# A change to a kernel

A Trainium2 kernel in raw Bass. Each change is traced through the code before it is run; then its result is given, and at the end why.

## The inputs

From the reference program:

~~~python
kernel_name = 'mk_early_fusion_d1_tok_img1024_r4_94a5b7'
~~~

The reference program's inputs, by name, type and shape:

~~~text
x: float32 [64, 3, 96, 96]
txt: float32 [64, 77, 256]
L0_tok_W: float32 [256, 768]
L0_tok_b: float32 [256]
L0_tok_cls_token: float32 [1, 1, 256]
L0_tok_pos_enc: float32 [1, 37, 256]
L0_attn_Wq: float32 [256, 256]
L0_attn_bq: float32 [256]
L0_attn_Wk: float32 [256, 256]
L0_attn_bk: float32 [256]
L0_attn_Wv: float32 [256, 256]
L0_attn_bv: float32 [256]
L0_attn_Wo: float32 [256, 256]
L0_attn_bo: float32 [256]
L0_ffn_gate_w: float32 [8, 256]
L0_ffn_w_gate: float32 [8, 128, 256]
L0_ffn_w_up: float32 [8, 128, 256]
L0_ffn_w_down: float32 [8, 256, 128]
~~~

## The kernel

This version passes the check below. Parts that the changes do not touch are left out, as marked.

~~~python
from contextlib import ExitStack
import numpy as np
import concourse.bass as bass
from concourse import mybir
F32 = mybir.dt.float32
F32R = mybir.dt.float32r
BF16 = mybir.dt.bfloat16
I32 = mybir.dt.int32
U32 = mybir.dt.uint32
ALU = mybir.AluOpType
ACT = mybir.ActivationFunctionType
AX_X = mybir.AxisListType.X
P = 128
# ... lines 14 to 19 left out
TOKENS = IMAGES * TOK
# ... lines 21 to 30 left out
EXPERTS = 8
INNER = 128
REGION = TOKENS + P
# ... lines 34 to 40 left out
TILES = (TOKENS + EXPERTS * (P - 1)) // P
NO_TOKEN = 1 << 20
EARLY_PAIRS = 23
EARLY_TILES = 32
LATE_TILES = TILES - EARLY_TILES
ENDS_W = 2 * EXPERTS + 1
assert EARLY_TILES <= (EARLY_PAIRS * 2 * TOK - EXPERTS * (P - 1)) // P and EARLY_TILES == LATE_TILES
# ... lines 48 to 55 left out
SLOT_W = EARLY_TILES * EXPERTS + EARLY_TILES
# ... lines 57 to 59 left out
RANK_AT, EARLY_AT = KC * KVW, 320
# ... lines 61 to 68 left out
class Turn:
# ... lines 70 to 78 left out
    def within(self, count):
        return not self.fixed or 0 <= self.n < count
# ... lines 81 to 86 left out
def build(nc, x, txt, w_tok, pos, wq, bq, wkgv, wo, wo_rows, bias, drop, bias_kv, bo_col, wgu_in, wdown_in, ids, consts, slots, out):
    scratch = nc.dram_tensor("sorted_rows", (EXPERTS * REGION + P, ROW), F32, kind="Internal").ap()
    with ExitStack() as ctx:
# ... lines 90 to 95 left out
        def sem(name):
            return ctx.enter_context(nc.semaphore(name))
# ... lines 98 to 103 left out
        slots_s = sb("slots_s", [1, SLOT_W])
# ... lines 105 to 118 left out
        for name, (height, width) in CONSTS.items():
            con[name] = con_s[0:height, at:at + width]
            at += width
# ... lines 122 to 136 left out
        early_f = sb("early_f", [EXPERTS, 3])
        held_i = sb("held_i", [EXPERTS, 2], I32)
        tiles_f = sb("tiles_f", [EXPERTS, 2])
        ends = sb("ends", [1, 2, ENDS_W])
        tail_at = sb("tail_at", [1, EXPERTS], I32)
        past = sb("past", [1, EARLY_TILES, EXPERTS])
        past_n = sb("past_n", [1, EARLY_TILES, EXPERTS])
        slot_e = sb("slot_e", [1, EARLY_TILES])
        slot_s = sb("slot_s", [1, EARLY_TILES])
        slot_r = sb("slot_r", [1, EARLY_TILES])
        slot_r2 = sb("slot_r2", [1, EARLY_TILES])
        slot_row = sb("slot_row", [1, TILES], I32)
        slot_expert = sb("slot_expert", [1, TILES], I32)
# ... lines 150 to 184 left out
            first = sb("first", [TOK, 2], at=room)
# ... lines 186 to 222 left out
        early_held, early_ends = b_att[0:EXPERTS, 0, EARLY_AT:EARLY_AT + 1], b_att[0:1, 0, EARLY_AT:EARLY_AT + ENDS_W]
        early_before = b_att[0:EXPERTS, 0, EARLY_AT + 32:EARLY_AT + 33]
# ... lines 225 to 243 left out
        posb_ready = sem("posb_ready")
        weight_hi = sem("weight_hi")
        s_posb = sem("s_posb")
        w_hi = sem("w_hi")
        w_lo = sem("w_lo")
        weight_step = sem("weight_step")
        x_loaded = [sem(f"x_loaded{k}") for k in range(4)]
        x_hi_ready = sem("x_hi_ready")
        x_lo_ready = sem("x_lo_ready")
        unit_done = sem("unit_done")
        patches_ready = sem("patches_ready")
        patch_in = [sem(f"patch_in{k}") for k in range(len(ROW_SETS))]
        s_in = [sem(f"s_in{k}") for k in range(2)]
        stats1_done = sem("stats1_done")
        mv1_ready = sem("mv1_ready")
        rstd1_step = sem("rstd1_step")
        xn_ready = sem("xn_ready")
        turn_done = sem("turn_done")
        xnT_hi_ready = sem("xnT_hi_ready")
        xnT_lo_ready = sem("xnT_lo_ready")
        q_done = sem("q_done")
        q_parts = sem("q_parts")
        q_ready = sem("q_ready")
        kvp_done = sem("kvp_done")
        kv_parts = sem("kv_parts")
        k_ready = sem("k_ready")
        v_ready = sem("v_ready")
        room_ready = sem("room_ready")
        kvm_done = sem("kvm_done")
        kv_ready = sem("kv_ready")
        apply_done = sem("apply_done")
        den_done = sem("den_done")
        z_done = sem("z_done")
        attn_ready = sem("attn_ready")
        turn_attn_done = sem("turn_attn_done")
        attnT_hi_ready = sem("attnT_hi_ready")
        attnT_lo_ready = sem("attnT_lo_ready")
        wo_done = sem("wo_done")
        h2_ready = sem("h2_ready")
        stats2_done = sem("stats2_done")
        mv2_ready = sem("mv2_ready")
        rstd2_step = sem("rstd2_step")
        gate_step = sem("gate_step")
        gate_pe = sem("gate_pe")
        kg_done = sem("kg_done")
        bias_step = sem("bias_step")
        dropped = sem("dropped")
        s_bias = sem("s_bias")
        bo_gate_ready = sem("bo_gate_ready")
        gate_part_ready = sem("gate_part_ready")
        bias_row_done = sem("bias_row_done")
        bias_row_ready = sem("bias_row_ready")
        bias_seeded = sem("bias_seeded")
        logits_ready = sem("logits_ready")
        top_ready = sem("top_ready")
        top_n_ready = sem("top_n_ready")
        ranked_ready = sem("ranked_ready")
        first_ready = sem("first_ready")
        chosen_ready = sem("chosen_ready")
        so_far_ready = sem("so_far_ready")
        tanh_ready = sem("tanh_ready")
        rank_done = sem("rank_done")
        place_ready = sem("place_ready")
        field_step = sem("field_step")
        scattered = [sem(f"scattered{k}") for k in range(4)]
        table_pe = sem("table_pe")
        table_step = sem("table_step")
        table_ready = sem("table_ready")
        tail_zeroed = sem("tail_zeroed")
        row_loaded = [sem(f"row_loaded{k}") for k in range(4)]
        centred_ready = sem("centred_ready")
        turn_x_done = sem("turn_x_done")
        xsT_ready = sem("xsT_ready")
        gu_done = sem("gu_done")
        silu_ready = sem("silu_ready")
        act_ready = sem("act_ready")
        turn_a_done = sem("turn_a_done")
        actT_ready = sem("actT_ready")
        down_done = sem("down_done")
        result_ready = sem("result_ready")
# ... lines 324 to 329 stand in the diff
        EXPERT_LOAD = 16
        STEPS_B = range(3, DUOS + 1)
        GU_STEPS, DOWN_STEPS = (8, 9, 11, 12, 14, 15, 17, 18), (22, 24)
        def ahead(eng, value):
            return value if isinstance(value, int) else eng.to_reg(value)
        def straight(steps, step):
            for i in steps:
                step(Turn(0, i))
        def zero_tails(eng, experts):
            eng.wait_ge(table_ready, 1)
            tail = [eng.alloc_register(f"tail{e}") for e in experts]
            eng.reg_load(tail, tail_at[0:1, experts[0]:experts[-1] + 1])
            for register in tail:
                at = eng.snap(register, min_val=0, max_val=EXPERTS * REGION - P)
                eng.dma_start(scratch[bass.ds(at, P), :], tail_rows[:]).then_inc(tail_zeroed, 16)
        def units(eng, unit, order):
            for what in order:
                if what == "steady":
                    with eng.Fori(1, PT // 4) as m:
                        for c in range(4):
                            unit(Turn(m, c))
                elif isinstance(what, int):
                    unit(Turn(0, what))
                else:
                    what()
        def row_pieces(pairs):
            pieces = []
            for image in range(2 * pairs[0], 2 * pairs[-1] + 2):
                first, end = image * PATCHES, (image + 1) * PATCHES
                for t in range(first // P, (end - 1) // P + 1):
                    pieces.append((image, t, max(first, t * P), min(end, (t + 1) * P)))
            return pieces
        def pos_bank(n):
            return (b_w[:, 0, :], b_w[:, 1, :], b_t[:, :], b_v[:, :], b_kg[:, 1, :])[n]
        def patch_bank(t):
            bank = (b_att, b_kg)[(t.c // 2) % 2]
            return bank[:, t.c % 2, 0:D]
        block = ctx.enter_context(nc.Block())
        @block.sync
        def _(sp):
            def load_unit(u):
                k = u.slot(4)
                if u.had(4):
                    sp.wait_ge(x_lo_ready, u.upto(4))
                sp.dma_start(x_in[:, k * X_UNIT:(k + 1) * X_UNIT], x[bass.ds(u.n, 1)]).then_inc(x_loaded[k], 16)
            def load_text(n):
                p = Turn(0, n)
                if p.had(2):
                    sp.wait_ge(mv1_ready, p.upto(2))
                sp.dma_start(rows_all[CLS_AT + 1:TOK, 2 * n:2 * n + 2, 0:D],
                             txt[:, 2 * n:2 * n + 2]).then_inc(s_in[p.slot(2)], 16)
            def patch_rows(k):
                for image, t, first, end in row_pieces(ROW_SETS[k]):
                    at = first - image * PATCHES
                    sp.wait_ge(patches_ready, t + 1)
                    sp.dma_start(rows_all[at:at + end - first, image, 0:D],
                                 patch_out[first - t * P:end - t * P, t]).then_inc(patch_in[k], 16)
            def load_expert(e):
                sp.dma_start(wgu[:, e], wgu_in[:, e * KC * 2 * INNER:(e + 1) * KC * 2 * INNER]
                             .rearrange("p (k d) -> p k d", k=KC)).then_inc(s_expert_w, 16)
            def load_down(n):
                if n == 0:
                    for k in range(len(ROW_SETS)):
                        sp.wait_ge(patch_in[k], 16 * len(row_pieces(ROW_SETS[k])))
                half = slice(n * EXPERTS // 2, (n + 1) * EXPERTS // 2)
                sp.dma_start(wdown[:, half], wdown_in.rearrange("p (e d) -> p e d", e=EXPERTS)[:, half]).then_inc(s_down_w, 16)
            def cls_rows(n):
                half = slice(n * IMAGES // 2, (n + 1) * IMAGES // 2)
                sp.dma_start(rows_all[CLS_AT:CLS_AT + 1, half, 0:D],
                             cls_row[:].rearrange("p (a d) -> p a d", a=1).to_broadcast([1, IMAGES // 2, D])
                             ).then_inc(s_cls_rows, 16)
            W_HALF = FC // 2 * D
            sp.dma_start(pos_s[:], pos).then_inc(s_pos, 16)
            sp.dma_start(w_tok_raw[:, 0:W_HALF], w_tok[:, 0:W_HALF]).then_inc(s_tokw, 16)
            load_unit(Turn(0, 0))
            sp.dma_start(w_tok_raw[:, W_HALF:], w_tok[:, W_HALF:]).then_inc(s_tokw2, 16)
            load_unit(Turn(0, 1))
            for n in (2, 3):
                load_unit(Turn(0, n))
            sp.dma_start(con_s[:], consts).then_inc(s_const, 16)
            sp.dma_start(ids_s[:], ids).then_inc(s_const, 16)
            sp.dma_start(slots_s[:], slots).then_inc(s_const, 16)
# ... lines 412 to 461 left out
            def load_tile(t):
# ... lines 463 to 465 left out
                if k == 0:
                    sp.reg_load(start, slot_row[0:1, t.n:t.n + 4])
                at = sp.snap(start[k], min_val=0, max_val=EXPERTS * REGION)
                sp.dma_start(rows_all[:, t.n, :], scratch[bass.ds(at, P), :]).then_inc(row_loaded[m % 4], 16)
            sp.wait_ge(s_prep, 1)
            sp.dma_start(scratch[EXPERTS * REGION:EXPERTS * REGION + P, :], tail_rows[:]).then_inc(tail_zeroed, 16)
            sp.wait_ge(early_ready, 1)
            sp.wait_ge(h2_ready, EARLY_TILES // 2)
            for k in range(4):
                sp.wait_ge(scattered[k], 2 * 16 * len(range(k, EARLY_PAIRS, 4)))
            for n in range(EARLY_TILES):
                load_tile(Turn(0, n, 1))
            zero_tails(sp, range(EXPERTS))
            sp.wait_ge(table_ready, 2)
            sp.wait_ge(tail_zeroed, 16 * (EXPERTS + 1))
            for k in range(4):
                sp.wait_ge(scattered[k], 2 * 16 * PAIRS // 4)
            sp.wait_ge(h2_ready, PAIRS)
            for n in range(EARLY_TILES, TILES):
                load_tile(Turn(0, n, 1))
            for k in range(RESULT_RING):
                sp.wait_ge(stored[k], 16 * TILES // RESULT_RING)
        @block.gpsimd
        def _(pool):
            G = nc.gpsimd
            def rstd1_of(p):
                k = p % 8
                pool.wait_ge(s_prep, 1)
                pool.wait_ge(mv1_ready, p + 1)
                if p >= 1:
                    pool.wait_ge(rstd1_step, 5 * p)
                if p >= 8:
                    pool.wait_ge(logits_ready, p - 7)
                G.tensor_scalar(ve1[:, 0, :], mv1[:, p % 2, :, 1], LN_EPS, None, ALU.add).then_inc(rstd1_step, 1)
                G.tensor_scalar(ve1[:, 1, :], mv1[:, p % 2, :, 0], -1.0, None, ALU.mult).then_inc(rstd1_step, 1)
                pool.wait_ge(rstd1_step, 5 * p + 2)
                G.tensor_tensor(rstd1[:, k, :], ve1[:, 0, :], half_neg[0:TOK, :], ALU.pow).then_inc(rstd1_step, 1)
                pool.wait_ge(rstd1_step, 5 * p + 3)
                G.tensor_tensor(shift1[:, k, :], ve1[:, 1, :], rstd1[:, k, :], ALU.mult).then_inc(rstd1_step, 1)
                G.tensor_tensor(spread1[:, k, :], ve1[:, 0, :], rstd1[:, k, :], ALU.mult).then_inc(rstd1_step, 1)
            def rstd2_of(p):
                k = p % 4
                pool.wait_ge(mv2_ready, p + 1)
                if p >= 1:
                    pool.wait_ge(rstd2_step, 5 * p)
                if p >= 1:
                    pool.wait_ge(top_n_ready, p)
                if p >= 4:
                    pool.wait_ge(centred_ready, p - 3)
                G.tensor_scalar(ve2[:], mv2[:, k, :, 1], LN_EPS, None, ALU.add).then_inc(rstd2_step, 1)
                G.tensor_scalar(mean_neg[:, k, :], mv2[:, k, :, 0], -1.0, None, ALU.mult).then_inc(rstd2_step, 1)
                pool.wait_ge(rstd2_step, 5 * p + 1)
                G.tensor_tensor(rstd2[:, k, :], ve2[:], half_neg[0:TOK, :], ALU.pow).then_inc(rstd2_step, 1)
                pool.wait_ge(rstd2_step, 5 * p + 3)
                G.tensor_copy(rows[:, k, :, MEAN], mv2[:, k, :, 0]).then_inc(rstd2_step, 1)
                pool.wait_ge(rstd1_step, 5 * p + 5)
                G.tensor_tensor(ratio[:], spread1[:, p % 8, :], rstd2[:, k, :], ALU.mult).then_inc(rstd2_step, 1)
            def top_value(p):
                pool.wait_ge(top_ready, p + 1)
                pool.wait_ge(rstd2_step, 5 * p + 5)
                if p >= 2:
                    pool.wait_ge(tanh_ready, p - 1)
                G.tensor_tensor(top_n[:, p % 2, :], top[:, p % 2, :], ratio[:], ALU.mult).then_inc(top_n_ready, 1)
            def count_chosen(p):
                pool.wait_ge(chosen_ready, p + 1)
                if p >= 1:
                    pool.wait_ge(rank_done, p)
                    pool.wait_ge(so_far_ready, p)
                G.tensor_tensor(so_far[0:TOK, (p + 1) % 2], so_far[0:TOK, p % 2], chosen[:, p % 2],
                                ALU.add).then_inc(so_far_ready, 1)
            def scatter(p):
                k = p % 4
                pool.wait_ge(tanh_ready, p + 1)
                pool.wait_ge(centred_ready, p + 1)
                G.tensor_scalar(route_w[:], tanh_top[:, p % 2, :], 1.0, 0.5, ALU.add, ALU.mult).then_inc(field_step, 1)
                G.tensor_copy(rows[:, k, :, ID].bitcast(I32), ids_s[:, 2 * p:2 * p + 2]).then_inc(field_step, 1)
                pool.wait_ge(field_step, 4 * p + 1)
                G.tensor_tensor(rows[:, k, :, GAIN], route_w[:], rstd2[:, k, :], ALU.mult).then_inc(field_step, 1)
                pool.wait_ge(place_ready, p + 1)
                G.tensor_copy(place[:, k, :], place_f[:, k, :]).then_inc(field_step, 1)
                pool.wait_ge(field_step, 4 * p + 4)
                for b in range(2):
                    G.indirect_dma_start(
# ... lines 549 to 554 stand in the diff
                if 0 <= i - 4:
                    scatter(i - 4)
                if 0 <= i + 2 < PAIRS:
                    rstd1_of(i + 2)
# ... lines 559 to 564 stand in the diff
                done[0] += 1
                pool.wait_ge(bias_step, done[0])
            def bias_parts(columns):
                for r, first in enumerate(BIAS_ROWS):
                    below = slice(first, BIAS_R)
                    whole, part = bias_s[below, columns], bias_bf[below, columns]
                    bias_link(G.tensor_copy(part, whole))
                    if r < 2:
                        rest = slice(BIAS_ROWS[r + 1], BIAS_R)
                        bias_link(G.tensor_tensor(bias_s[rest, columns], bias_s[rest, columns], bias_bf[rest, columns], ALU.subtract))
            def drop_first(weights, columns):
                width = columns.stop - columns.start
                return G.tensor_tensor(weights, weights, drop_s[:, columns].rearrange("p (k w) -> p k w", k=1).to_broadcast([P, KC, width]),
                                       ALU.subtract)
            bias_link(G.memset(bias_s[:], 0.0))
            bias_link(G.memset(bias_bf[BIAS_ROWS[1]:], 0.0))
            pool.wait_ge(s_bias, 16 * len(BIAS_ROWS))
            bias_parts(slice(0, D))
            pool.wait_ge(s_weights, 16 * WEIGHT_DMAS)
            drop_first(wkgv_k[:, :, D:KGW], slice(D, KGW)).then_inc(dropped, 1)
            drop_first(wkgv_k[:, :, 0:D], slice(0, D)).then_inc(dropped, 1)
            drop_first(wkgv_k[:, :, KGW:], slice(KGW, KGW + D)).then_inc(dropped, 1)
            pool.wait_ge(dropped, 2)
            G.tensor_scalar(wkgv_k[0:1, 0, 0:D], bias_kv_s[:, 0:D], 1.0, None, ALU.add).then_inc(dropped, 1)
            pool.wait_ge(dropped, 4)
            G.tensor_copy(wkgv_k[0:1, 0, KGW:], bias_kv_s[:, D:]).then_inc(dropped, 1)
            drop_first(wq_k, slice(KGW + D, DROP_W)).then_inc(dropped, 1)
            pool.wait_ge(bo_gate_ready, 1)
            bias_parts(slice(D, KGW))
            step(-2)
            step(-1)
            pool.wait_ge(s_const, 16 * CONST_DMAS)
            pool.wait_ge(s_posb, 2)
            pool.wait_ge(patches_ready, PT)
            for i in range(PAIRS + 1):
                step(i)
            count_chosen(PAIRS - 2)
            scatter(PAIRS - 3)
            rstd2_of(PAIRS - 2)
            top_value(PAIRS - 2)
            scatter(PAIRS - 2)
            count_chosen(PAIRS - 1)
            rstd2_of(PAIRS - 1)
            top_value(PAIRS - 1)
            scatter(PAIRS - 1)
            def duo_step(j):
                if (j - 1).within(DUOS):
                    m = j - 1
                    pool.wait_ge(result_ready, m.upto())
                    for t in tiles_of(m):
                        k = t.slot(RESULT_RING)
                        G.indirect_dma_start(
                            out=out, out_offset=bass.IndirectOffsetOnAxis(ap=rows_all[:, t.n, ID:ID + 1].bitcast(I32), axis=0),
                            in_=result[:, k, :], in_offset=None,
                            bounds_check=TOKENS - 1, oob_is_err=False).then_inc(stored[k], 16)
            straight(range(1, DUOS + 1), duo_step)
        @block.scalar
        def _(act):
            S = nc.scalar
            def unit(u):
                k = u.slot(4)
                act.wait_ge(x_loaded[k], 16 * u.rounds(4))
                if u.had(X_RING):
                    act.wait_ge(unit_done, u.upto(X_RING))
                S.copy(xp_hi[:, u.slot(X_RING)].rearrange("p f n -> p (f n)"), x_in[:, k * X_UNIT:(k + 1) * X_UNIT]).then_inc(x_hi_ready, 1)
            def turned(bank=b_t):
                return bank[:, 0:4 * TOK].rearrange("p (k t) -> p k t", k=KC)
            def attention_high(p):
                act.wait_ge(turn_attn_done, p + 1)
                if p >= 1:
                    act.wait_ge(wo_done, p)
                S.copy(attnT_hi[:], turned(turn_attn_bank(p))).then_inc(attnT_hi_ready, 1)
            def bias_row():
                act.wait_ge(bias_row_done, 1)
                S.copy(bias_rows[:], b_w[0:TOK, 0, 0:KGW]).then_inc(bias_row_ready, 1)
            def seed_bias(p):
                act.wait_ge(bias_row_ready, 1)
                act.wait_ge(q_parts, p + 2)
                S.copy(b_w[0:TOK, :, 0:KGW], bias_rows[:].rearrange("p (b w) -> p b w", b=1).to_broadcast([TOK, 2, KGW])).then_inc(bias_seeded, 1)
            def tanh(p):
# ... lines 645 to 796 left out
        def _(dve):
# ... lines 798 to 828 left out
            def patches_out(t):
# ... lines 830 to 832 left out
                V.tensor_tensor(patch_out[:, t.n], patch_bank(t), posb[:, t.n % POS_TILES], ALU.add).then_inc(patches_ready, 1)
# ... lines 834 to 850 left out
            def stats_1(p):
                for k, pairs in enumerate(ROW_SETS):
# ... lines 853 to 868 left out
            def masked(p):
# ... lines 870 to 872 left out
                V.tensor_tensor(kv_sb[:], b_kv.rearrange("p a (j w) -> p a j w", j=1).to_broadcast([P, 2 * KC, PARTS, KVP]),
                                mask.rearrange("p (a j w) -> p a j w", a=1, j=PARTS).to_broadcast([P, 2 * KC, PARTS, KVP]),
                                ALU.mult).then_inc(kv_ready, 1)
            def queries(p):
# ... lines 877 to 879 left out
                V.scalar_tensor_tensor(qT[:], q_exp[:], 1.0, q_relu[:], ALU.min, ALU.add).then_inc(q_ready, 1)
            def keys(p):
                dve.wait_ge(kv_parts, p + 1)
                if p >= 1:
                    dve.wait_ge(kvm_done, p)
                V.scalar_tensor_tensor(k_sb[:], k_exp[:], 1.0, b_kg[0:TOK, :, 0:D], ALU.min, ALU.max).then_inc(k_ready, 1)
            def residual(p):
                dve.wait_ge(wo_done, p + 1)
                if p >= 4:
                    dve.wait_ge(scattered[p % 4], 32 * (p // 4))
                V.tensor_tensor(rows[:, p % 4, :, 0:D], out_banks(p)[0:TOK, :, 0:D],
                                rows_all[0:TOK, 2 * p:2 * p + 2, 0:D], ALU.add).then_inc(h2_ready, 1)
            def gate_logits(p):
                dve.wait_ge(wo_done, p + 1)
                dve.wait_ge(gate_part_ready, p + 1)
                for b in range(2):
                    last = V.scalar_tensor_tensor(logits[:, p % 2, b, :], out_banks(p)[0:TOK, b, D:KGW], rstd1[:, p % 8, b:b + 1],
                                                  gate_part[:, p % 4, b, :], ALU.mult, ALU.add)
                last.then_inc(logits_ready, 1)
            def stats_2(p):
                dve.wait_ge(h2_ready, p + 1)
                if p >= 4:
                    dve.wait_ge(rstd2_step, 5 * (p - 3))
                stats(lambda b: rows[:, p % 4, b, 0:D], stats2, mv2[:, p % 4], stats2_done, mv2_ready, p)
            def attention(p):
                dve.wait_ge(den_done, p + 1)
                V.reciprocal(z[:], den[:]).then_inc(z_done, 1)
                dve.wait_ge(z_done, p + 1)
                dve.wait_ge(apply_done, p + 1)
                if p >= 1:
                    dve.wait_ge(turn_attn_done, p)
                pieces = b_att[0:TOK, :, 0:KC * KVW].rearrange("p b (a w) -> p b a w", w=KVP)
                for b in range(2):
                    last = V.tensor_tensor(
                        attn[:, b, :].rearrange("p (a h e) -> p a h e", a=PARTS * KC, h=HPC // PARTS),
                        pieces[:, b, :, 0:PART].rearrange("p a (h e) -> p a h e", h=HPC // PARTS),
                        z[:, b, :].rearrange("p (a h o) -> p a h o", a=PARTS * KC, o=1).to_broadcast([TOK, PARTS * KC, HPC // PARTS, DH]),
                        ALU.mult)
                last.then_inc(attn_ready, 1)
            def route(p):
                dve.wait_ge(logits_ready, p + 1)
                if p >= 2:
                    dve.wait_ge(top_n_ready, p - 1)
                V.tensor_reduce(top[:, p % 2, :], logits[:, p % 2], AX_X, ALU.max).then_inc(top_ready, 1)
                dve.wait_ge(top_ready, p + 1)
                for b in range(2):
                    last = V.scalar_tensor_tensor(ranked[:, b, :], logits[:, p % 2, b, :], top[:, p % 2, b:b + 1],
                                                  con["c_weight8"], ALU.is_equal, ALU.mult)
                last.then_inc(ranked_ready, 1)
                dve.wait_ge(ranked_ready, p + 1)
                V.tensor_reduce(first[:], ranked[:], AX_X, ALU.max).then_inc(first_ready, 1)
                dve.wait_ge(first_ready, p + 1)
                if p >= 2:
                    dve.wait_ge(so_far_ready, p - 1)
                    dve.wait_ge(rank_done, p - 1)
                V.tensor_tensor(chosen[:, p % 2], ranked[:],
                                first[:].rearrange("p (b a) -> p b a", a=1).to_broadcast([TOK, 2, EXPERTS]),
                                ALU.is_equal).then_inc(chosen_ready, 1)
            def places(p):
                dve.wait_ge(rank_done, p + 1)
                if p < PAIRS - 3:
                    dve.wait_ge(kvm_done, p + 4)
                else:
                    dve.wait_ge(place_ready, p)
                if p == PAIRS - 2:
                    dve.wait_ge(wo_done, PAIRS)
                for b in range(2):
                    last = V.tensor_tensor_reduce(place_e[:, b, :], rank_bank(p)[:, b * EXPERTS:(b + 1) * EXPERTS],
                                                  chosen[:, p % 2, b, :], 1.0, 0.0, ALU.mult, ALU.add,
                                                  place_f[:, p % 4, b:b + 1])
                last.then_inc(place_ready, 1)
            def early_link(ins, count):
                ins.then_inc(early_chain, 1)
                dve.wait_ge(early_chain, count)
            def early_count():
                dve.wait_ge(early_pe, 1)
                dve.wait_ge(kvm_done, EARLY_PAIRS + 4)
                early_link(V.tensor_scalar(early_i[:, 0:1], early_held, con["c_regcol"][:, 0:1], None, ALU.subtract), 1)
                early_link(V.tensor_scalar(early_i[:, 1:2], early_i[:, 0:1], P.bit_length() - 1, None, ALU.logical_shift_right), 2)
                early_link(V.tensor_copy(early_f[:, 0:1], early_i[:, 1:2]), 3)
# ... lines 960 to 982 stand in the diff
                if i == EARLY_PAIRS + 4:
                    early_count()
                if i == EARLY_PAIRS + 5:
# ... lines 986 to 997 stand in the diff
                    stats_1(i + 2)
                if 0 <= i - 3:
                    route(i - 3)
                if 0 <= i:
                    keys(i)
                if 0 <= i - 2:
                    residual(i - 2)
                    gate_logits(i - 2)
                if 0 <= i - 1:
                    attention(i - 1)
                if 0 <= i + 1 < PAIRS:
                    tokens_low(i + 1)
                if 0 <= i - 2:
                    stats_2(i - 2)
            def gate_centred():
                dve.wait_ge(gate_pe, 1)
                V.tensor_tensor(gate_c[:], wkgv_k[:, :, D:KGW], gate_mean.rearrange("p (k e) -> p k e", k=1).to_broadcast([P, KC, EXPERTS]),
                                ALU.subtract).then_inc(gate_step, 1)
            def gate_columns():
                dve.wait_ge(gate_pe, 2)
                dve.wait_ge(s_bias, 16 * len(BIAS_ROWS))
                V.tensor_copy(wo_gate, wo_gates.rearrange("p (k e) -> p k e", k=KC)).then_inc(gate_step, 1)
                V.tensor_copy(bias_s[:, D:KGW], bo_gate).then_inc(bo_gate_ready, 1)
            def weight_low(n):
                whole, high, to = ((wkgv_raw, wkgv_hi, wkgv_lo), (wq_raw, wq_hi, wq_lo), (wo_raw, wo_hi, wo_lo))[n]
                dve.wait_ge(weight_hi, n + 1)
                low(to[:].rearrange("p k d -> p (k d)"), whole, high[:].rearrange("p k d -> p (k d)")).then_inc(weight_step, 1)
            def room_setup():
                for n in (PT - 2, PT - 1):
                    patches_out(Turn(0, n))
                dve.wait_ge(patches_ready, PT)
                V.memset(v_sb[:, :, :, :, PART:], 1.0)
                V.memset(rows[:, :, :, ID + 1:], 0.0).then_inc(room_ready, 1)
            units(dve, unit, [
                position, lambda: w_tok_part(0), 0, lambda: w_tok_part(1), 1, 2, 3, 4, 5, tables, *range(6, 10),
                gate_centred, 10, 11, gate_columns, 12, lambda: weight_low(0), 13, lambda: weight_low(1), lambda: step(-2), 14,
                lambda: weight_low(2), 15, 16, 17, lambda: step(-1), room_setup])
            for i in range(PAIRS):
                step(i)
            def act_of(m):
                dve.wait_ge(silu_ready, m.upto())
                if m.had(2):
                    dve.wait_ge(turn_a_done, m.upto(2))
                for t in tiles_of(m):
                    up = t.slot(2) * D + INNER
                    last = V.scalar_tensor_tensor(act_u[:, t.slot(4)], b_gu[m.slot(2)][:, up:up + INNER], rows_all[:, t.n, GAIN:GAIN + 1],
                                                  silu_g[:, t.slot(4)], ALU.mult, ALU.mult)
                last.then_inc(act_ready, 1)
            def result_of(m):
                dve.wait_ge(down_done, m.upto())
                if m.had(RESULT_RING // DUO):
                    for t in tiles_of(m):
                        dve.wait_ge(stored[t.slot(RESULT_RING)], 16 * t.rounds(RESULT_RING, RESULT_RING))
                for t in tiles_of(m):
                    at = t.slot(2) * D
                    last = V.scalar_tensor_tensor(result[:, t.slot(RESULT_RING)], rows_all[:, t.n, 0:D], rows_all[:, t.n, MEAN:MEAN + 1],
                                                  down_bank(m)[:, at:at + D], ALU.add, ALU.add)
                last.then_inc(result_ready, 1)
            def duo_step(j):
                if j.within(DUOS):
                    act_of(j)
                if (j - 1).within(DUOS):
                    result_of(j - 1)
            def table_link(ins, count):
                ins.then_inc(table_step, 1)
# ... lines 1063 to 1068 stand in the diff
                table_link(V.tensor_copy(tiles_f[:, 0:1], held_i[:, 1:2]), 3)
# ... lines 1070 to 1075 stand in the diff
                V.tensor_reduce(slot_e[:], past[:], AX_X, ALU.add)
                table_link(V.tensor_tensor(past_n[:], past[:], over_slots(ends[:, 1, EXPERTS:2 * EXPERTS]), ALU.mult), 7)
            def late_rows():
                table_link(V.tensor_reduce(slot_s[:], past_n[:], AX_X, ALU.add), 8)
                table_link(V.scalar_tensor_tensor(slot_r[:], slot_s[:], -float(P), slots_s[:, EARLY_TILES * EXPERTS:],
                                                  ALU.mult, ALU.add), 9)
                table_link(V.scalar_tensor_tensor(slot_r2[:], slot_e[:], float(REGION), slot_r[:], ALU.mult, ALU.add), 10)
                V.tensor_scalar(slot_row[:, EARLY_TILES:], slot_r2[:], ends[:, 1, 2 * EXPERTS:], float(EXPERTS * REGION),
                                ALU.add, ALU.min)
                V.tensor_scalar(slot_expert[:, EARLY_TILES:], slot_e[:], float(EXPERTS - 1), None, ALU.min).then_inc(table_ready, 1)
            masked(PAIRS - 1)
            places(PAIRS - 4)
            queries(PAIRS - 1)
            attention_low(PAIRS - 2)
            route(PAIRS - 3)
            attention(PAIRS - 1)
            residual(PAIRS - 2)
            gate_logits(PAIRS - 2)
            route(PAIRS - 2)
            attention_low(PAIRS - 1)
            act_of(Turn(0, 0))
            places(PAIRS - 3)
            stats_2(PAIRS - 2)
            act_of(Turn(0, 1))
            residual(PAIRS - 1)
            gate_logits(PAIRS - 1)
            result_of(Turn(0, 0))
            route(PAIRS - 1)
            places(PAIRS - 2)
            stats_2(PAIRS - 1)
            duo_step(Turn(0, 2))
            places(PAIRS - 1)
            late_count()
            duo_step(Turn(0, 3))
            late_slots()
            duo_step(Turn(0, 4))
            late_rows()
            straight(range(5, DUOS + 1), duo_step)
        @block.tensor
        def _(pe):
            T = nc.tensor
            def product(to, left, right, start, stop, seeded=False):
                (left_hi, left_lo), (right_hi, right_lo) = left, right
                T.matmul(to, left_hi, right_hi, start=start, stop=False, skip_group_check=seeded)
                T.matmul(to, left_hi, right_lo, start=False, stop=False, skip_group_check=seeded)
                return T.matmul(to, left_lo, right_hi, start=False, stop=stop, skip_group_check=seeded)
            def unit(u):
                xk = u.slot(X_RING)
                if u.had(4):
                    pe.wait_ge(patches_ready, u.upto(4))
                pe.wait_ge(x_lo_ready, u.upto())
                for f in range(FC):
                    if u.fixed and u.n == 0 and f % (FC // 2) == 0:
                        pe.wait_ge(w_lo, f // (FC // 2) + 1)
                    last = product(patch_bank(u), (xp_hi[:, xk, f, :], xp_lo[:, xk, f, :]),
                                   (w_tok_hi[:, f, :], w_tok_lo[:, f, :]), f == 0, f == FC - 1)
                last.then_inc(unit_done, 1)
            def rank(p):
                pe.wait_ge(chosen_ready, p + 1)
                if p >= 1:
                    pe.wait_ge(so_far_ready, p)
                if p < PAIRS - 3:
                    pe.wait_ge(attn_ready, p + 3)
                elif p == PAIRS - 3:
                    pe.wait_ge(attn_ready, PAIRS)
                else:
                    pe.wait_ge(place_ready, p)
                if p == PAIRS - 2:
                    pe.wait_ge(attnT_lo_ready, PAIRS)
                if p == PAIRS - 1:
                    pe.wait_ge(logits_ready, PAIRS)
                ranks = rank_bank(p)
                T.matmul(ranks, earlier[:], chosen[:, p % 2].rearrange("p b e -> p (b e)"), start=True, stop=False)
                T.matmul(ranks[:, EXPERTS:], ones_bf[0:TOK, :], chosen[:, p % 2, 0, :], start=False, stop=False)
                for b in range(2):
                    last = T.matmul(ranks, ones_bf[:, :], so_far[:, p % 2, b:b + 1, :].to_broadcast([P, 2, EXPERTS]),
                                    start=False, stop=(b == 1))
                last.then_inc(rank_done, 1)
            def key_value(p):
                pe.wait_ge(k_ready, p + 1)
# ... lines 1156 to 1246 left out
            def early_count():
                pe.wait_ge(so_far_ready, EARLY_PAIRS)
                pe.wait_ge(attn_ready, EARLY_PAIRS + 3)
                for b in range(2):
                    last = T.matmul(early_held, so_far[:, EARLY_PAIRS % 2, b, :], ones_bf[:, 0:1], start=(b == 0), stop=(b == 1))
                last.then_inc(early_pe, 1)
            def early_slots():
                pe.wait_ge(early_chain, 3)
                pe.wait_ge(attn_ready, EARLY_PAIRS + 4)
                T.matmul(early_ends, early_f[:, 0:1], con["c_tri"], start=True, stop=True)
                T.matmul(early_before, con["c_before"], early_f[:, 0:1], start=True, stop=True).then_inc(early_pe, 1)
            def step(i):
                if i == EARLY_PAIRS + 4:
                    early_count()
                if i == EARLY_PAIRS + 5:
                    early_slots()
# ... lines 1263 to 1302 left out
            def warm(count):
                for _ in range(count):
# ... lines 1305 to 1327 left out
            def load_experts(g):
                if g * EXPERT_LOAD < EARLY_TILES:
                    pe.wait_ge(early_ready, 1)
                else:
                    pe.wait_ge(table_ready, 2)
                pe.reg_load(expert_of[g % 2], slot_expert[0:1, g * EXPERT_LOAD:(g + 1) * EXPERT_LOAD])
# ... lines 1334 to 1405 left out
            def late_slots():
                pe.wait_ge(table_step, 4)
                T.matmul(tile_ends, tiles_f[:, 1:2], con["c_tri"], start=True, stop=False)
                T.matmul(tile_ends, early_f[:, 2:3], con["c_gap"], start=False, stop=True).then_inc(table_pe, 1)
# ... lines 1410 to 1442 left out
def constants():
# ... lines 1444 to 1448 left out
    region[TOK, 0:EXPERTS] = e * REGION
    tables = {
# ... lines 1451 to 1455 left out
        "c_regcol": (e * REGION).astype(f)[:, None],
# ... lines 1457 to 1462 left out
    for name, (height, width) in CONSTS.items():
        packed[0:height, at:at + width] = tables[name]
        at += width
    return packed
def slot_constants():
    t = np.arange(EARLY_TILES)
# ... lines 1469 to 1536 left out
~~~

## The check

Each version is built for the chip and then run in the instruction-level simulator with its race detector on. The run must end, and the outputs must be finite and agree with the reference within bounds. A version can fail by a data race, a semaphore race, a deadlock, NaN or inf, wrong values, a read of memory that it has not written, or a refusal by the build. The simulator fills memory that was never written with NaN and refuses most reads of bytes that still belong to an earlier tile.

## Change 1, to the kernel above

~~~diff
--- before.py
+++ after.py
@@ -324,6 +324,9 @@
         early_pe = sem("early_pe")
         early_chain = sem("early_chain")
         early_ready = sem("early_ready")
+        early_ends_ready = sem("early_ends_ready")
+        early_past_ready = sem("early_past_ready")
+        early_slot_step = sem("early_slot_step")
         stored = [sem(f"stored{k}") for k in range(RESULT_RING)]
         SMALL_DMAS, WEIGHT_DMAS = 1, 7
         CONST_DMAS = 3
@@ -549,6 +552,24 @@
                         out=scratch[0:EXPERTS * REGION, :],
                         out_offset=bass.IndirectOffsetOnAxis(ap=place[:, k, b:b + 1], axis=0),
                         in_=rows[:, k, b, :], in_offset=None).then_inc(scattered[k], 16)
+            def over_slots(ap):
+                return ap.rearrange("p (a e) -> p a e", a=1).to_broadcast([1, EARLY_TILES, EXPERTS])
+            def early_link(ins, count):
+                ins.then_inc(early_slot_step, 1)
+                pool.wait_ge(early_slot_step, count)
+            def early_past():
+                pool.wait_ge(early_past_ready, 1)
+                early_link(G.tensor_tensor(past_n[:], past[:], over_slots(ends[:, 0, EXPERTS:2 * EXPERTS]), ALU.mult), 1)
+            def early_sums():
+                for n, width in enumerate((EXPERTS // 2, EXPERTS // 4, EXPERTS // 8)):
+                    G.tensor_tensor(past[:, :, 0:width], past[:, :, 0:width], past[:, :, width:2 * width], ALU.add)
+                    early_link(G.tensor_tensor(past_n[:, :, 0:width], past_n[:, :, 0:width], past_n[:, :, width:2 * width], ALU.add), 2 + n)
+            def early_rows():
+                early_link(G.tensor_scalar(slot_r[:], past_n[:, :, 0], -float(P), None, ALU.mult), 5)
+                early_link(G.tensor_tensor(slot_r2[:], slot_r[:], slots_s[:, EARLY_TILES * EXPERTS:], ALU.add), 6)
+                early_link(G.tensor_scalar(slot_s[:], past[:, :, 0], float(REGION), None, ALU.mult), 7)
+                G.tensor_tensor(slot_row[:, 0:EARLY_TILES], slot_s[:], slot_r2[:], ALU.add)
+                G.tensor_copy(slot_expert[:, 0:EARLY_TILES], past[:, :, 0]).then_inc(early_ready, 1)
             def step(i):
                 if 0 <= i - 3:
                     rstd2_of(i - 3)
@@ -559,6 +580,11 @@
                 if 0 <= i - 3:
                     top_value(i - 3)
                     count_chosen(i - 3)
+                if i == EARLY_PAIRS + 5:
+                    early_past()
+                if i == EARLY_PAIRS + 6:
+                    early_sums()
+                    early_rows()
             done = [0]
             def bias_link(ins):
                 ins.then_inc(bias_step, 1)
@@ -960,23 +986,16 @@
             def early_ends_out():
                 dve.wait_ge(early_pe, 2)
                 dve.wait_ge(kvm_done, EARLY_PAIRS + 5)
-                V.tensor_copy(ends[:, 0], early_ends)
-                early_link(V.tensor_scalar(early_f[:, 1:2], early_before, -1.0, float(EARLY_TILES), ALU.mult, ALU.add), 4)
+                V.tensor_copy(ends[:, 0], early_ends).then_inc(early_ends_ready, 1)
+                V.tensor_scalar(early_f[:, 1:2], early_before, -1.0, float(EARLY_TILES), ALU.mult, ALU.add).then_inc(early_chain, 1)
+            def early_share():
+                dve.wait_ge(early_chain, 4)
+                V.scalar_tensor_tensor(early_f[:, 2:3], early_f[:, 1:2], 0.0, early_f[:, 0:1], ALU.max, ALU.min).then_inc(early_chain, 1)
+                dve.wait_ge(early_ends_ready, 1)
+                V.tensor_tensor(past[:], slots_s[:, 0:EARLY_TILES * EXPERTS].rearrange("p (t e) -> p t e", t=EARLY_TILES),
+                                over_slots(ends[:, 0, 0:EXPERTS]), ALU.is_ge).then_inc(early_past_ready, 1)
             def over_slots(ap):
                 return ap.rearrange("p (a e) -> p a e", a=1).to_broadcast([1, EARLY_TILES, EXPERTS])
-            def early_slots():
-                early_link(V.scalar_tensor_tensor(early_f[:, 2:3], early_f[:, 1:2], 0.0, early_f[:, 0:1], ALU.max, ALU.min), 5)
-                early_link(V.tensor_tensor(past[:], slots_s[:, 0:EARLY_TILES * EXPERTS].rearrange("p (t e) -> p t e", t=EARLY_TILES),
-                                           over_slots(ends[:, 0, 0:EXPERTS]), ALU.is_ge), 6)
-                V.tensor_reduce(slot_e[:], past[:], AX_X, ALU.add)
-                early_link(V.tensor_tensor(past_n[:], past[:], over_slots(ends[:, 0, EXPERTS:2 * EXPERTS]), ALU.mult), 7)
-            def early_rows():
-                early_link(V.tensor_reduce(slot_s[:], past_n[:], AX_X, ALU.add), 8)
-                early_link(V.scalar_tensor_tensor(slot_r[:], slot_s[:], -float(P), slots_s[:, EARLY_TILES * EXPERTS:],
-                                                  ALU.mult, ALU.add), 9)
-                early_link(V.scalar_tensor_tensor(slot_r2[:], slot_e[:], float(REGION), slot_r[:], ALU.mult, ALU.add), 10)
-                V.tensor_copy(slot_row[:, 0:EARLY_TILES], slot_r2[:])
-                V.tensor_copy(slot_expert[:, 0:EARLY_TILES], slot_e[:]).then_inc(early_ready, 1)
             def step(i):
                 if 0 <= i - 1:
                     masked(i - 1)
@@ -986,12 +1005,10 @@
                     early_ends_out()
                 if 0 <= i - 4:
                     places(i - 4)
-                if i == EARLY_PAIRS + 5:
-                    early_slots()
-                if i == EARLY_PAIRS + 6:
-                    early_rows()
                 if 0 <= i - 2:
                     attention_low(i - 2)
+                if i == EARLY_PAIRS + 5:
+                    early_share()
                 if 0 <= i - 1:
                     queries(i - 1)
                 if 0 <= i + 2 < PAIRS:
@@ -1063,6 +1080,7 @@
                 dve.wait_ge(table_step, count)
             def late_count():
                 dve.wait_ge(table_pe, 1)
+                dve.wait_ge(early_chain, 5)
                 V.tensor_copy(tail_at[:], region_ends).then_inc(table_ready, 1)
                 table_link(V.tensor_scalar(held_i[:, 0:1], region_end, con["c_regcol"][:, 0:1], float(P - 1), ALU.subtract, ALU.add), 1)
                 table_link(V.tensor_scalar(held_i[:, 1:2], held_i[:, 0:1], P.bit_length() - 1, None, ALU.logical_shift_right), 2)
@@ -1070,6 +1088,7 @@
                 table_link(V.tensor_tensor(tiles_f[:, 1:2], tiles_f[:, 0:1], early_f[:, 2:3], ALU.subtract), 4)
             def late_slots():
                 dve.wait_ge(table_pe, 2)
+                dve.wait_ge(early_ready, 1)
                 table_link(V.tensor_copy(ends[:, 1], tile_ends), 5)
                 table_link(V.tensor_tensor(past[:], slots_s[:, 0:EARLY_TILES * EXPERTS].rearrange("p (t e) -> p t e", t=EARLY_TILES),
                                            over_slots(ends[:, 1, 0:EXPERTS]), ALU.is_ge), 6)
~~~

### Trace

1. The hunks in order.
 - Three semaphores are added: `early_ends_ready`, `early_past_ready`, `early_slot_step`.
 - GpSimd gains `over_slots`, `early_link`, `early_past`, `early_sums`, `early_rows`. They touch `past`, `past_n`, `slot_r`, `slot_r2`, `slot_s`, `slot_row`, `slot_expert`, `slots_s` and `ends[:, 0]`.
 - GpSimd `step` calls them at i = 28 and 29, since `EARLY_PAIRS` is 23.
 - VectorE `early_ends_out` loses its own wait for count 4. `early_share` is new; the old `early_slots` and `early_rows` go.
 - VectorE `step` calls `early_share` at i = 28, after `attention_low`.
 - `late_count` waits `early_chain` 5, and `late_slots` waits `early_ready` 1.

2. Are both trips reached? `TILES` is 64, because `EARLY_TILES == LATE_TILES` is asserted with 32. So `TOKENS` lies between 7176 and 7303, and `EARLY_TILES <= (46 * TOK - 1016) // 128` needs TOK of at least 112. TOK 114 with 64 images gives 7296 tokens and `PAIRS` 32; this is inferred, as the defining lines are left out. GpSimd runs `range(PAIRS + 1)` and VectorE `range(PAIRS)`, so 28 and 29 occur on both.

3. `early_chain` counts. `early_count` takes it to 1, 2, 3 with a wait after each. TensorE waits 3 before its tile-end matmuls. `early_ends_out` waits `early_pe` 2, which those matmuls raise, and then increments to 4. `early_share` waits 4 and increments to 5. `late_count` waits 5. All increments come from VectorE, and each value has one source. No wait can be met by a different increment.

4. Does the lost wait in `early_ends_out` expose the PSUM bytes? `early_ends` and `early_before` lie in `b_att[..., 0, 320...]`, in a bank which attention products also use. The reads are the copy, which raises `early_ends_ready`, and the `tensor_scalar`, which raises `early_chain` to 4. Before `queries(27)`, `early_share` waits for both. `queries(27)` raises `q_ready` to 28 and `attention(27)` later raises `attn_ready` to 28. `rank(25)`, a next writer of that bank, waits `attn_ready` 28. The apply lines are left out, but a product for pair 27 uses `qT`, which `queries(27)` writes after those waits. Between the two places stand only `places(24)` and `attention_low(26)`, both readers. The reads are therefore complete before the signals that release the bank.

5. The `early_share` operands. `early_f[:, 0:1]` was completed at count 3 and column 1 at count 4, so column 2 reads settled data. `past` reads `ends[:, 0, 0:8]` after `early_ends_ready` 1. This matters because the Trainium skill says the VectorE drain does not make a same-engine read-after-write safe; here each such read has a semaphore. The `past` instruction does not read `early_f`, so no wait on 5 is needed there.

6. GpSimd's first access. `early_past` waits `early_past_ready` 1, raised by the instruction that writes `past`. VectorE had already waited on the `ends` copy before issuing that instruction, so `ends[:, 0, 8:16]` is ordered too. `slots_s` arrives by a DMA counted in `s_const`, and GpSimd waits `16 * CONST_DMAS` = 48 before step 0; all three loads are in. Everything involved is SBUF, and mult, add and cast copy are operations GpSimd already performs here.

7. `early_sums` by hand. The count after `early_past` is 1. For n = 0, width 4: `past[..., 0:4] += past[..., 4:8]` without increment, then the same for `past_n` with count 2 and a wait. For n = 1, width 2, count 3. For n = 2, width 1, count 4. After it `past[:, :, 0]` holds the number of passed experts and `past_n[:, :, 0]` the sum, matching the old reductions. In-place operands coincide exactly in the first half, and the second half is disjoint from the output.

8. Is the un-incremented `past` add a race for the next round? The next round reads it after waiting on the following instruction's increment. The skill warns that consecutive Pool instructions are not a barrier between Q7 cores: a core may read stale bytes that a *different* core wrote. All these tiles are `[1, ...]`, so core 0 owns every byte, and the skill gives each Q7 strict FIFO. The later instruction's completion therefore covers the earlier add. The same holds for `slot_row`, written just before the `slot_expert` copy that raises `early_ready`.

9. `early_rows`. Counts 5, 6, 7: `slot_r = -128 * past_n`, `slot_r2 = slot_r + slots_s` tail, `slot_s = REGION * past`. Then `slot_row = slot_s + slot_r2`, cast to I32, and `slot_expert` is cast from `past[:, :, 0]`. This equals the old `slot_e * REGION + slot_s * -128 + constant`. The largest region offset is about 8 * 7424 = 59392, exact in fp32. Each read follows the wait for its producer.

10. Can it hang? Before `early_past`, GpSimd step 28 does `rstd2_of(25)`, `scatter(24)`, `rstd1_of(30)`, `top_value(25)`, `count_chosen(25)`. They need VectorE's `stats_2(25)` of step 27, `places(24)`, `stats_1(30)`, and `route(25)` of step 28. VectorE up to `early_share` needs `early_pe` 2, `kvm_done` 28, and `rank_done` 25. `rank(24)` needs `so_far_ready` 24, from GpSimd step 26. `early_count` on TensorE needs `so_far_ready` 23. `route(25)` needs `top_n_ready` 24 and `so_far_ready` 24, from steps 27 and 26. Nothing VectorE does before step 28's end needs GpSimd's `early_past`.

11. Consumers of `early_ready`. SP waits for it before `load_tile`, and TensorE in `load_experts`, whose call site is left out; the printed helper belongs to the expert phase. GpSimd reaches it at the end of step 29, after `count_chosen(26)`, which needs `route(26)` of VectorE step 29. That runs without the expert phase. `late_slots` on VectorE comes after `places(31)`, by which time GpSimd has passed step 29.

12. Reuse in the late half. `late_slots` rewrites `past` and `past_n`, and `late_rows` rewrites `slot_s`, `slot_r`, `slot_r2`. GpSimd's last readers are the `slot_row` add and the `slot_expert` copy, both before `early_ready` fires; `late_slots` waits 1. `slot_e` is now written only in the late half, and read only there. `late_count` reads `early_f[:, 2:3]` after count 5, and TensorE reads it after `table_step` 4, which follows that wait.

13. Three semaphores join the list, and no tile is added. The riskiest new access is VectorE overwriting `past` in `late_slots` after GpSimd's in-place sums; `dve.wait_ge(early_ready, 1)` closes it. The un-incremented GpSimd adds come second and are closed by the waited increment of the instruction that follows each. The forecast is a pass.

Verdict before the run: it passes the check (chance of passing: 87 in 100).

### Result

The version was refused by the build.

~~~text
AssertionError: tensor_tensor on nc.gpsimd: an integer add needs in0, in1 and out of one dtype, got dt.float32, dt.float32 and dt.int32 (neuron-cc: NCC_EBIR028 "Integer TensorTensor operation add requires matching dtypes for all operands"); convert first, or use nc.vector.tensor_tensor
  line 491, in build: @block.gpsimd
  line 626, in _: step(i)
  line 587, in step: early_rows()
  line 571, in early_rows: G.tensor_tensor(slot_row[:, 0:EARLY_TILES], slot_s[:], slot_r2[:], ALU.add)
~~~

## Trying a fix

The build refuses a GpSimd `tensor_tensor` add whose inputs are float32 and whose output is int32. The message's line 571 is the `slot_row` add in `early_rows`: `slot_s` and `slot_r2` are float32 tiles, while `slot_row` is declared with I32. The replaced VectorE code summed into `slot_r2` and converted with a separate `tensor_copy`; the change folded the conversion into the add. A repair can sum in float32 and convert afterwards. `slot_r` can take the sum, because its only early reader, the `slot_r2` add, is complete at count 6. The sum needs its own count, 8, before the copy reads it. Converting the inputs first would need int32 tiles. The other printed GpSimd adds of the change work in `past`, `past_n`, `slot_r`, `slot_r2` and `slots_s`, all float32, so they need no edit.

~~~diff
--- before.py
+++ after.py
@@ -569,5 +569,6 @@
                 early_link(G.tensor_tensor(slot_r2[:], slot_r[:], slots_s[:, EARLY_TILES * EXPERTS:], ALU.add), 6)
                 early_link(G.tensor_scalar(slot_s[:], past[:, :, 0], float(REGION), None, ALU.mult), 7)
-                G.tensor_tensor(slot_row[:, 0:EARLY_TILES], slot_s[:], slot_r2[:], ALU.add)
+                early_link(G.tensor_tensor(slot_r[:], slot_s[:], slot_r2[:], ALU.add), 8)
+                G.tensor_copy(slot_row[:, 0:EARLY_TILES], slot_r[:])
                 G.tensor_copy(slot_expert[:, 0:EARLY_TILES], past[:, :, 0]).then_inc(early_ready, 1)
             def step(i):
~~~

The add now has one dtype throughout, and the int32 conversion is a `tensor_copy`, as `scatter` already does for `place`. Count 8 follows 7 with a wait, and `slot_r` is free after count 6 and is rewritten on VectorE only after `early_ready`. The values stay whole numbers far below 2^24. What remains is a second fault that the refusal hid, such as a race at the GpSimd adds and copies without an increment, which rest on the order within the engine. Chance of passing: 86 in 100.

The patched version passed the check.

The pass confirms that a float32 sum followed by a converting copy satisfies the build and leaves the outputs right in the simulator; the patched version was not run on a chip. The patch cures the fault. Its wait on count 8 orders the copy after the sum that it reads. It costs one more GpSimd instruction and gives up no part of the change. No other printed place needs the same repair.

## Why change 1 failed

On `nc.gpsimd`, a `tensor_tensor` add with an int32 output is held to the integer rule: both inputs and the output need one dtype. The build's message states this, and the exact integer add on the Trainium skill's page "GPSIMD Engine Reference" has the same shape. Before the change the sum stayed in float32 on VectorE, and `V.tensor_copy(slot_row[:, 0:EARLY_TILES], slot_r2[:])` made the integers.

On a chip. The build refuses this version, so no program exists and nothing reaches a chip.

The trace in hindsight. Step 9 went wrong. It followed the sum into `slot_row`, noted it as "cast to I32", and checked only its size and order. Step 6 had cleared "mult, add and cast copy" as operations GpSimd already performs, without comparing the dtypes of each operand.

The printed GpSimd code gave a hint: `scatter` takes the places that VectorE forms in `place_f` and copies them with `G.tensor_copy(place[:, k, :], place_f[:, k, :])`. The declarations of both tiles are left out; that this copy makes integers is inferred from the use of `place` as the scatter's offsets. On VectorE, `late_rows` adds straight into `slot_row` with `tensor_scalar`, which is a different instruction on a different engine and so no precedent for the GpSimd add.

Step 8 holds: each un-incremented add is followed by an instruction whose increment is waited for, and that instruction's completion covers the earlier add. The patched version keeps the un-incremented adds in `early_sums`, and it passed the check.

Step 10 misplaced one count: `top_n_ready` 24 is raised by `top_value(23)` in GpSimd step 26, not step 27. The order it argues for still holds.

To carry over. When elementwise work moves from VectorE to GpSimd, compare the declared dtypes of both inputs and the output of every `tensor_tensor` add: an integer add whose three operands are not of one dtype, such as float32 inputs with an int32 output, is refused on `nc.gpsimd`. Sum in a float tile and convert with a copy, convert the inputs first, or leave the add on `nc.vector`.
